# A change to a kernel

A Trainium2 kernel in Tile. Each change is traced through the code before it is run; then its result is given, and at the end why.

## The inputs

From the reference program:

~~~python
kernel_name = 'mk_recurrent_d1_jaxref_r2_9564ea'
_drawn_inputs = setup_inputs
def setup_inputs(seed: int=0):
    np.random.seed(seed)
    _w = jnp.asarray
    def _L0_attn_setup():
        import jax, jax.numpy as jnp
        import numpy as np
        D_MODEL = 1024
        N_HEADS = 16
        HEAD_DIM = D_MODEL // N_HEADS
        SCALE = HEAD_DIM ** (-0.5)
        key = jax.random.key(seed)
        ks = jax.random.split(key, 9)
        B, L, D = (4, 2048, D_MODEL)
        s = 1.0 / np.sqrt(D)
        inp = {'x': jax.random.normal(ks[0], (B, L, D), dtype=jnp.float32)}
        inp['Wq'] = jax.random.normal(ks[1], (D, D), dtype=jnp.float32) * s
        inp['bq'] = jnp.zeros((D,), dtype=jnp.float32)
        inp['Wk'] = jax.random.normal(ks[2], (D, D), dtype=jnp.float32) * s
        inp['bk'] = jnp.zeros((D,), dtype=jnp.float32)
        inp['Wv'] = jax.random.normal(ks[3], (D, D), dtype=jnp.float32) * s
        inp['bv'] = jnp.zeros((D,), dtype=jnp.float32)
        inp['Wo'] = jax.random.normal(ks[4], (D, D), dtype=jnp.float32) * s
        inp['bo'] = jnp.zeros((D,), dtype=jnp.float32)
        return inp
    _L0_attn_in = _L0_attn_setup()
    def _L0_ffn_setup():
        import jax, jax.numpy as jnp
        import numpy as np
        E = 8
        K = 2
        CAP = 256
        H = 1024
        F = 4096
        key = jax.random.key(seed)
        ks = jax.random.split(key, 6)
        inp = {'hidden_states': jax.random.normal(ks[0], (2, 512, H), jnp.float32), 'router_w': jax.random.normal(ks[1], (E, H), jnp.float32) * (0.01 / np.sqrt(H)), 'w1': jax.random.normal(ks[2], (F, H), jnp.float32) * (1.0 / np.sqrt(H)), 'b1': jax.random.normal(ks[3], (F,), jnp.float32) * 0.01, 'w2': jax.random.normal(ks[4], (H, F), jnp.float32) * (1.0 / np.sqrt(F)), 'b2': jax.random.normal(ks[5], (H,), jnp.float32) * 0.01}
        return inp
    _L0_ffn_in = _L0_ffn_setup()
    _d = {'L0_attn_x': _L0_attn_in['x'], 'L0_attn_Wq': _L0_attn_in['Wq'], 'L0_attn_bq': _L0_attn_in['bq'], 'L0_attn_Wk': _L0_attn_in['Wk'], 'L0_attn_bk': _L0_attn_in['bk'], 'L0_attn_Wv': _L0_attn_in['Wv'], 'L0_attn_bv': _L0_attn_in['bv'], 'L0_attn_Wo': _L0_attn_in['Wo'], 'L0_attn_bo': _L0_attn_in['bo'], 'L0_ffn_router_w': _L0_ffn_in['router_w'], 'L0_ffn_w1': _L0_ffn_in['w1'], 'L0_ffn_b1': _L0_ffn_in['b1'], 'L0_ffn_w2': _L0_ffn_in['w2'], 'L0_ffn_b2': _L0_ffn_in['b2']}
    _x0 = _d['L0_attn_x']
    _d['L0_attn_x'] = jax.random.normal(jax.random.fold_in(jax.random.key(seed), 1), (4, 1024, 1024), dtype=_x0.dtype)
    del _x0
    return _d
def setup_inputs(seed=0):
    import zlib
    import numpy as np
    out = dict(_drawn_inputs(seed))
    spreads = {'L0_attn_bq': (0.0, 0.432),
     'L0_attn_bk': (0.0, 0.333),
     'L0_attn_bv': (0.0, 0.1),
     'L0_attn_bo': (0.0, 2.0)}
    factors = {'L0_ffn_b1': 8.0, 'L0_ffn_b2': 8.0}
    for name, (base, spread) in spreads.items():
        noise = np.random.default_rng([zlib.crc32(name.encode()), seed]).standard_normal(out[name].shape)
        drawn = base * np.exp(spread * noise) if base else spread * noise
        out[name] = jnp.asarray(drawn.astype(out[name].dtype))
    for name, factor in factors.items():
        out[name] = (out[name] * factor).astype(out[name].dtype)
    return out
~~~

## The kernel

This version passes the check below. Parts that the changes do not touch are left out, as marked.

~~~python
from contextlib import ExitStack
import concourse.bass as bass
import concourse.tile as tile
from concourse import mybir
from concourse._compat import with_exitstack
from concourse.masks import make_identity, make_upper_triangular
F32 = mybir.dt.float32
F32R = mybir.dt.float32r
BF16 = mybir.dt.bfloat16
I32 = mybir.dt.int32
AF = mybir.ActivationFunctionType
ALU = mybir.AluOpType
AX = mybir.AxisListType
PSUM = bass.MemoryType.PSUM
DRAM = bass.MemoryType.DRAM
P = 128
NT = 4096
D = 1024
NF = 4096
NE = 8
CAP = 256
NSEL = NE * CAP
HEAD = NSEL + CAP
L = 1024
BT = 512
NJ = BT // P
DC = D // P
NQ = 4
SQ = 32
NA = P // SQ
FQ = D // NA
NB = BT // SQ
KC = 2
NK = DC // KC
NC = NT // P
EPS = 1e-5
NXIN = 4
TP = 2 * BT
NP = NSEL // TP
AHEAD = 3
# ... lines 41 to 57 left out
):
    nc = tc.nc
    cp = ctx.enter_context(tc.tile_pool(name="const", bufs=1))
    dp = ctx.enter_context(tc.tile_pool(name="dp", bufs=1, space=DRAM))
    big = ctx.enter_context(tc.tile_pool(name="big", bufs=2))
    early = ctx.enter_context(tc.tile_pool(name="early", bufs=1))
    ht = early.tile([P, 4, BT], F32, name="ht")
    first = ctx.enter_context(ExitStack())
    gone = ctx.enter_context(ExitStack())
    kp = first.enter_context(tc.tile_pool(name="kp", bufs=1))
    wp = first.enter_context(tc.tile_pool(name="wp", bufs=AHEAD))
    tp = first.enter_context(tc.tile_pool(name="tp", bufs=2))
    xp = gone.enter_context(tc.tile_pool(name="xp", bufs=2, side="right"))
    wrp = gone.enter_context(tc.tile_pool(name="wrp", bufs=AHEAD, side="right"))
    trp = first.enter_context(tc.tile_pool(name="trp", bufs=2, space=PSUM))
    mmp = first.enter_context(tc.tile_pool(name="mmp", bufs=4, space=PSUM))
    xnd = dp.tile([nt, D], F32, name="xnd")
    kvs = dp.tile([nt, D], F32, name="kvs")
    lst = dp.tile([nt, 2], I32, name="lst")
    xtd = [dp.tile([7 * 2 * P, 4 * BT], F32, name=f"xtd_{p}") for p in range(NP)]
    ident = kp.tile([P, P], F32, name="ident")
    make_identity(nc, ident)
    tri = kp.tile([P, P], BF16, name="tri")
    make_upper_triangular(nc, tri, val=1.0, diag=True)
    ones_b = kp.tile([P, P], BF16, name="ones_b")
    nc.gpsimd.memset(ones_b, 1.0)
    ones = kp.tile([P, BT], F32, name="ones")
    nc.gpsimd.memset(ones, 1.0)
    mhalf = kp.tile([P, 1], F32, name="mhalf")
    nc.gpsimd.memset(mhalf, -0.5)
    acol = cp.tile([P, 1], F32, name="acol")
    for a in range(NA):
        nc.gpsimd.memset(acol[a * SQ : (a + 1) * SQ], float(a))
    ssum = kp.tile([2 * NE, NE], F32, name="ssum")
# ... lines 92 to 94 left out
    x0 = big.tile([P, 2, NJ, D], F32, tag="xt", name="x0")
    for j in range(NJ):
        nc.sync.dma_start(x0[:, 0, j], x[j * P : (j + 1) * P, :])
    lg = kp.tile([P, NE, NC], F32, name="lg")
    carry = kp.tile([P, 6 * DC], F32, name="carry")[:, :DC]
    def load_piece(src, n):
        wr = wrp.tile([P, DC, P], F32, tag="wr", name=f"wr_{n}")
        nc.sync.dma_start(wr, src)
        return wr
    def split_piece(pool, wr, n):
        ws = pool.tile([P, 2, DC, P], F32R, tag="ws", name=f"ws_{n}")
        split((ws[:, 0], ws[:, 1]), wr)
        return ws
    class Stream:
        def __init__(self, pool, ahead, srcs, name):
            self.pool, self.ahead, self.srcs, self.name = pool, ahead, srcs, name
            self.loaded, self.split, self.used = [], [], 0
        def load(self, upto):
            while len(self.loaded) < min(upto, len(self.srcs)):
                n = f"{self.name}{len(self.loaded)}"
                self.loaded.append(load_piece(self.srcs[len(self.loaded)], n))
        def prepare(self, upto):
            while len(self.split) < min(upto, len(self.srcs)):
                j = len(self.split)
                self.load(j + 1)
                self.split.append(split_piece(self.pool, self.loaded[j], f"{self.name}{j}"))
        def next(self, ahead=None):
            i = self.used
            self.used += 1
            self.prepare(i + (ahead or self.ahead))
            self.load(i + 2 * self.ahead - 1)
            return self.split[i]
    def products(ps, ws, mv, c0=0, c1=BT):
        for k in range(DC):
            nc.tensor.matmul(ps, ws[:, 0, k], mv[:, 0, k, c0:c1], start=k == 0, stop=False)
            nc.tensor.matmul(ps, ws[:, 0, k], mv[:, 1, k, c0:c1], start=False, stop=False)
            nc.tensor.matmul(ps, ws[:, 1, k], mv[:, 0, k, c0:c1], start=False, stop=k == DC - 1)
    def split(dst, src):
        nc.scalar.copy(dst[0], src)
        nc.vector.tensor_tensor(dst[1], src, dst[0].bitcast(F32), ALU.subtract)
    def apart(ins, group):
        tc.declare_no_dep(ins.ins, group=group, reason="rows of their own")
        tc.add_to_no_dep_group(group, ins.ins)
    tasks = []
    def put(items, at=0, every=1):
        for i, stages in enumerate(items):
            for k, stage in enumerate(stages, at + i * every):
                while len(tasks) <= k:
                    tasks.append([])
                if stage:
                    tasks[k].append(stage)
    def step():
        if tasks:
            for t in tasks.pop(0):
                t()
    def finish():
        while tasks:
            step()
    def moments(xin, n):
        st = tp.tile([P, 2, 6], F32, tag="st", name=f"st_{n}")
        for h in range(2):
            nc.vector.bn_stats(st[:, h], xin[:, h * 512 : (h + 1) * 512])
        mv = tp.tile([P, 2], F32, tag="mv", bufs=3, name=f"mv_{n}")
        nc.vector.bn_aggr(mv, st)
        ve = tp.tile([P, 1], F32, tag="ve", bufs=3, name=f"ve_{n}")
        nc.vector.tensor_scalar(ve, mv[:, 1:2], EPS, None, ALU.add)
        r = tp.tile([P, 1], F32, tag="r", bufs=3, name=f"r_{n}")
        nc.gpsimd.tensor_tensor(r, ve, mhalf, ALU.pow)
        return mv, ve, r
    def normed(xin, mv, ve, r, n, xn=None):
        t = tp.tile([P, 1], F32, tag="nt", name=f"nt_{n}")
        nc.vector.scalar_tensor_tensor(t, r, r, ve, ALU.mult, ALU.mult)
        nc.vector.tensor_scalar(t, t, -0.5, 1.5, ALU.mult, ALU.add)
        nc.vector.tensor_tensor(r, r, t, ALU.mult)
        if xn is None:
            xn = xp.tile([P, D], F32, tag="xn", name=f"xn_{n}")
        nc.vector.tensor_scalar(xn, xin, mv[:, 0:1], r, ALU.subtract, ALU.mult)
        return xn
    def by_quarter(rows_ap, r0, n, c0=0, w=FQ):
        return [
            rows_ap[r0 : r0 + n * SQ, a * FQ + c0 : a * FQ + c0 + w].rearrange(
                "(b j) f -> j b f", j=SQ
            )
            for a in range(NA)
        ]
    def part_of(t, a):
        return t[a * SQ : (a + 1) * SQ]
    in_order = [False]
    def in_turn(ins):
        if not in_order[0]:
            tc.keep_in_program_order(ins)
    def turned(dst, g):
        t = nc.vector.transpose(
            dst.rearrange("p c (b j) -> p b c j", j=SQ),
            g.rearrange("p (b c i) -> p b c i", b=NA, i=SQ),
        )
        in_turn(t)
    def columns(xt, c0, c1):
        w = xt.shape[-1]
        return slice(c0 % w, c0 % w + c1 - c0)
    def into_xt(xt, j, pt):
        cols = columns(xt, j * P, (j + 1) * P)
        split((xt[:, 0, :, cols], xt[:, 1, :, cols]), pt)
    def turn_rows(xt, j, g, n):
        pt = trp.tile([P, DC, P], F32, tag="tr", name=f"pt_{n}")
        turned(pt, g)
        into_xt(xt, j, pt)
    def by_chunk(t, order):
        return t.rearrange(f"p ({order} i) -> p a c i", a=NA, c=DC)
    def first_items(xt):
        def item(j):
            t = {}
            xj, nj = x0[:, 0, j], x0[:, 1, j]
            def stats():
                t["m"] = moments(xj, f"0_{j}")
            def turn():
                pt = trp.tile([P, DC, P], F32, tag="tr", name=f"pt_0_{j}")
                for c in range(DC):
                    nc.tensor.transpose(pt[:, c], nj[:, c * P : (c + 1) * P], ident)
                into_xt(xt, j, pt)
            def norm():
                normed(by_chunk(xj, "a c"), *t["m"], f"0_{j}", by_chunk(nj, "c a"))
            return stats, norm, turn
        return [item(j) for j in range(NJ)]
    def prep_item(xt, b, j, store):
# ... lines 220 to 222 left out
        def rows_in():
            t["x"] = xp.tile([P, D], F32, tag="xin", bufs=NXIN, name=f"xin_{n}")
            nc.sync.dma_start(t["x"], x[r0 : r0 + P, :])
        def stats():
            if store:
                nc.sync.dma_start(out[r0 : r0 + P, :], t["x"])
            t["m"] = moments(t["x"], n)
        def norm():
            t["n"] = normed(t["x"], *t["m"], n)
        def norm_out():
            nc.sync.dma_start(xnd[r0 : r0 + P, :], t["n"])
        def norm_in():
            g = xp.tile([P, D], F32, tag="xin", bufs=NXIN, name=f"xg_{n}")
            for a, src in enumerate(by_quarter(xnd, r0, NA)):
                nc.sync.dma_start(part_of(g, a).rearrange("p (b f) -> p b f", b=NA), src)
            t["g"] = g
# ... lines 239 to 242 left out
    def router(xt, b, j0, j1):
        w = (j1 - j0) * P
        cols = columns(xt, j0 * P, j1 * P)
        pl = mmp.tile([P, BT], F32, tag="mm", name=f"pl_{b}_{j0}")[:, :w]
# ... lines 247 to 252 left out
        lt = tp.tile([2 * NE, BT], F32, tag="t512", bufs=5, name=f"lt_{b}_{j0}")
        nc.scalar.copy(lt[:, :w], pl[: 2 * NE])
        def total():
            pr = mmp.tile([P, NJ, NE], F32, tag="mm", name=f"pr_{b}_{j0}")
            for j in range(j1 - j0):
                nc.tensor.matmul(pr[:, j], lt[:, j * P : (j + 1) * P], ssum, start=True, stop=True)
            nc.vector.tensor_copy(
                lg[:, :, b * NJ + j0 : b * NJ + j1],
                pr[:, : j1 - j0].rearrange("p j e -> p e j"),
            )
        return total
    def router_item(xt, b, j0=0, j1=NJ):
        t = {}
        def logits():
            t["total"] = router(xt, b, j0, j1)
        return [logits, lambda: t["total"]()]
    def put_block(xt, b, at, j0=0, j1=NJ, store=True):
        for j, k in zip(range(j0, j1), at):
            put([prep_item(xt, b, j, store)], k)
        put([router_item(xt, b, j0, j1)], at[j1 - j0 - 1] + 8)
    def elu1(ps, bcol, n, w):
        kb = tp.tile([P, BT], F32, tag="t512", bufs=5, name=f"kb_{n}")[:, :w]
        nc.scalar.activation(kb, ps, AF.Identity, bias=bcol)
        ex = tp.tile([P, BT], F32, tag="t512", bufs=5, name=f"ex_{n}")[:, :w]
        nc.vector.tensor_scalar(ex, kb, 0.0, None, ALU.min)
        nc.scalar.activation(ex, ex, AF.Exp)
        step()
        nc.vector.scalar_tensor_tensor(kb, kb, 1.0, ex, ALU.add, ALU.max)
        return kb
    stores = []
    def store_sums(**queue):
        while stores:
            stores.pop(0)(**queue)
    class Part:
        def __init__(self, xt, b, c0=0, c1=BT):
            self.xt, self.b, self.c0, self.c1 = xt, b, c0, c1
            self.w, self.r0 = c1 - c0, b * BT + c0
            self.x0 = columns(xt, c0, c1).start
            self.nb = self.w // SQ
        def chunk(self, e):
            self.n = f"{self.b}_{self.c0}_{e}"
            self.ps = [
                mmp.tile([P, BT], F32, tag="mm", name=f"p{a}_{self.n}")[:, : self.w]
                for a in "kv"
            ]
        def products(self, i, ws, c0=0, c1=None):
            c1 = self.w if c1 is None else c1
            products(self.ps[i][:, c0:c1], ws, self.xt, self.x0 + c0, self.x0 + c1)
        def keys(self, e):
            self.ph = elu1(self.ps[0], bk[:, e : e + 1], self.n, self.w)
        def sums(self, e, end=False):
# ... lines 304 to 307 left out
            ks = tp.tile([P, BT], F32, tag="t512", bufs=5, name=f"ks_{self.n}")[:, :w]
# ... lines 309 to 314 left out
            if c == 0:
                tag, bufs, nb = ("ke", 1, self.nb) if end else ("kr", 2, NB)
                self.rows = kq.tile(
# ... lines 318 to 322 left out
            if c == DC // 2 - 1:
                def store(t=self.rows[:, : self.nb], queue=nc.scalar):
                    for a, dst in enumerate(by_quarter(kvs, r0, self.nb, h * FQ // 2, FQ // 2)):
                        queue.dma_start(dst, part_of(t, a).rearrange("p b c i -> p b (c i)"))
# ... lines 327 to 357 left out
    def routing(rp, ncol):
        def t3(name, dt=F32):
            return rp.tile([P, NE, ncol], dt, name=f"{name}_{ncol}")
        def t2(name, dt=F32):
            return rp.tile([P, ncol], dt, name=f"{name}_{ncol}")
        def over_e(a):
            return a.rearrange("p e c -> p c e")
        def wide(a):
            return a.unsqueeze(1).to_broadcast([P, NE, ncol])
# ... lines 367 to 372 left out
        oh = rp.tile([P, NE, 2, ncol], BF16, name=f"oh_{ncol}")
        ohf = oh.rearrange("p e k c -> p (e k c)")
        keep_on = rp.tile([P, NE, 2 * ncol], F32, name=f"keep_on_{ncol}")
        rank = t3("rank")
        work = rp.tile([P, NE, 2, ncol], F32, name=f"work_{ncol}")
        row = rp.tile([P, ncol, 2], I32, name=f"row_{ncol}")
        slot = t2("slot", I32)
        def constants():
            nc.gpsimd.iota(
                rank, pattern=[[-1, NE], [0, ncol]], base=NE, channel_multiplier=0,
                allow_small_or_imprecise_dtypes=True,
            )
            nc.gpsimd.iota(tid_i, pattern=[[P, ncol]], base=0, channel_multiplier=1)
            nc.gpsimd.tensor_copy(tid, tid_i)
            nc.gpsimd.memset(keep_on, 1.0)
            nc.gpsimd.memset(keep_on[:, :, 0:1], 0.0)
# ... lines 389 to 409 left out
        def places():
            pp = mmp.tile([P, 512], F32, tag="mm", name=f"pp_{ncol}")[:, :w]
            nc.tensor.matmul(pp, tri, ohf, start=True, stop=True)
            pa = mmp.tile([P, 512], F32, tag="mm", name=f"pa_{ncol}")[:, :w]
            nc.tensor.matmul(pa, ones_b, ohf, start=True, stop=True)
            cnt = rp.tile([P, NE], F32, name=f"cnt_{ncol}")
# ... lines 416 to 419 left out
            inc = rp.tile([P, w], F32, name=f"inc_{ncol}")
# ... lines 421 to 435 left out
        def slots():
            p2 = mmp.tile([P, 2, ncol], F32, tag="mm", name=f"p2_{ncol}")
# ... lines 438 to 449 left out
        def scatters():
            for c in range(ncol):
                apart(
                    nc.gpsimd.indirect_dma_start(
                        out=lst,
                        out_offset=bass.IndirectOffsetOnAxis(ap=slot[:, c : c + 1], axis=0),
                        in_=row[:, c],
                        in_offset=None,
                    ),
                    f"lst{ncol}",
                )
        return [constants, best, places, slots, scatters]
    def new_xt(n):
        return big.tile([P, 2, DC, BT], F32R, tag="xt", name=f"xt_{n}")
    class Slots:
        def __init__(self, s):
            self.s = s
            self.it = cp.tile([P, NJ, 2], I32, name=f"it_{s}")
            self.half = cp.tile([P, 2, NJ], I32, name=f"half_{s}")
            self.raw = cp.tile([P, NB, 1], I32, name=f"raw_{s}")
            self.at = cp.tile([P, NB, 1], I32, name=f"at_{s}")
            self.eighth = cp.tile([P, 2, NB], I32, name=f"eighth_{s}")
        def places(self):
            rows_ap = lst[self.s * BT : (self.s + 1) * BT, :]
            for a in range(NA):
                in_turn(
                    nc.gpsimd.dma_start(
                        part_of(self.raw, a),
                        rows_ap[:, 0:1].rearrange("(b j) w -> j b w", j=SQ),
                    )
                )
            in_turn(
                nc.gpsimd.tensor_scalar(self.at, self.raw, float(NA), acol, ALU.mult, ALU.add)
            )
        def load(self):
            rows_ap = lst[self.s * BT : (self.s + 1) * BT, :]
            in_turn(nc.gpsimd.dma_start(self.it, rows_ap.rearrange("(j p) w -> p j w", p=P)))
            for h in range(2):
                nc.gpsimd.tensor_scalar(
                    self.eighth[:, h], self.at[:, :, 0], 2.0, float(h), ALU.mult, ALU.add
                )
                nc.gpsimd.tensor_scalar(
                    self.half[:, h], self.it[:, :, 0], 2.0, float(h), ALU.mult, ALU.add
                )
        def weight(self, j):
            return self.it.bitcast(F32)[:, j, 1:2]
        def quarters(self, g, src, j):
            for b in range(NA):
                gather(
                    g[:, b * FQ : (b + 1) * FQ],
                    src.rearrange("n (a f) -> (n a) f", a=NA),
                    self.at[:, j * NA + b],
                )
        def eighths(self, g, src, h, j):
            for b in range(NA):
                gather(
                    g[:, b * P : (b + 1) * P],
                    src.rearrange("n (a h f) -> (n a h) f", a=NA, h=2),
                    self.eighth[:, h, j * NA + b : j * NA + b + 1],
                )
    def gather(dst, src, idx):
        in_turn(
            nc.gpsimd.indirect_dma_start(
                out=dst,
                out_offset=None,
                in_=src,
                in_offset=bass.IndirectOffsetOnAxis(ap=idx, axis=0),
            )
        )
# ... lines 519 to 521 left out
            def fetch():
                for i in range(2):
                    g[i] = buf(f"g{p}_{j}_{i}")
                    slots[2 * p + i].quarters(g[i], xnd, j)
            def turn():
                for i in range(2):
                    r = buf(f"x{p}_{j}_{i}")
                    turned(r.rearrange("p (c t) -> p c t", c=DC), g[i])
                    v[0, i], v[1, i] = r[:, :BT], r[:, BT:]
            def out_of(i, src):
                o = buf(f"o{p}_{j}_{i}")
                oh = o.bitcast(F32R).rearrange("p (u h k t) -> h p u k t", u=2, h=2, k=2)
                split((oh[0], oh[1]), src.rearrange("p (u k t) -> p u k t", u=2, k=2))
                dst = xtd[p].rearrange("(i u p) (s t) -> i u p s t", i=7, u=2, s=4)[i - 1]
                for u, ou in enumerate(o.rearrange("p (u s t) -> u p s t", u=2, s=4)):
                    nc.gpsimd.dma_start(dst[u, :, :, j * P : (j + 1) * P], ou)
            def plain():
                out_of(1, v[0, 0])
                out_of(2, v[1, 0])
            def sums():
                t = buf(f"t{p}_{j}")
                v["t1"], v["t2"] = t[:, :BT], t[:, BT:]
                nc.vector.tensor_tensor(v["t1"], v[0, 1], v[0, 0], ALU.subtract)
                nc.vector.tensor_tensor(v["t2"], v[1, 1], v["t1"], ALU.subtract)
                out_of(6, v["t2"])
            def sums2():
                nc.vector.tensor_tensor(v[0, 1], v[1, 1], v[0, 1], ALU.subtract)
                nc.vector.tensor_tensor(v[1, 0], v[1, 0], v["t2"], ALU.subtract)
                out_of(7, v[0, 1])
                out_of(5, v["t1"])
            def rest():
                out_of(4, v[1, 0])
                out_of(3, v[1, 1])
            return fetch, turn, plain, sums, sums2, rest
        return [item(j) for j in range(NJ)]
    def kv_srcs(blocks):
        return [w[e] for _ in range(blocks) for e in range(DC) for w in (wk, wv)]
# ... lines 559 to 561 left out
    stream = Stream(wp, AHEAD, srcs, "w")
    stream.load(2)
    bs = cp.tile([P, 3 * DC + NF // P], F32, name="bs")
    nc.sync.dma_start(bs, bias)
    bq, bk, bv = (bs[:, i * DC : (i + 1) * DC] for i in range(3))
    b1 = bs[:, 3 * DC :]
    rw_raw = kp.tile([P, DC, NE], F32, name="rw_raw")
    nc.sync.dma_start(rw_raw, rw)
    rws = kp.tile([P, DC, 2 * NE], F32R, name="rws")
    def store_x0():
        for j in range(NJ):
            nc.sync.dma_start(out[j * P : (j + 1) * P, :], x0[:, 0, j])
    def store_n0(j):
        xn = xp.tile([P, D], F32, tag="xn", name=f"n0_{j}")
        nc.vector.tensor_copy(by_chunk(xn, "a c"), by_chunk(x0[:, 1, j], "c a"))
        nc.sync.dma_start(xnd[j * P : (j + 1) * P, :], xn)
    order = {mybir.EngineType.PE, mybir.EngineType.DVE, mybir.EngineType.Activation}
    kq = first.enter_context(tc.tile_pool(name="kq", bufs=2))
    slots = [Slots(s) for s in range(NSEL // BT)]
    def chosen_items():
        def item(i, j):
            g = xp.tile([P, D], F32, tag="xin", bufs=NXIN, name=f"gx_{i}_{j}")
            def turn():
                turned(
                    work[:, 2 * i : 2 * i + 2, :, j * P : (j + 1) * P].rearrange(
                        "p h c t -> p (h c) t"
                    ),
                    g,
                )
            slots[i].quarters(g, xnd, j)
            return turn
        return [lambda i=i, j=j: item(i, j) for i in range(2) for j in range(NJ)]
    def chosen_sums():
        nc.vector.tensor_tensor(work[:, 2], work[:, 3], work[:, 2], ALU.subtract)
        nc.vector.tensor_tensor(ht, work[:, 2], work[:, 0], ALU.add)
    def left_quarter(dst, src, i, j):
        nc.sync.dma_start(
            dst.rearrange("p m (k f) -> p m k f", k=4),
            src[4 * i : 4 * i + 4, :, 4 * j : 4 * j + 4].rearrange("m p k f -> p m k f"),
        )
    later = {}
    uid = [0]
    def name(n):
        uid[0] += 1
        return f"{n}_{uid[0]}"
    class Unit:
        def __init__(self, side, i):
            pool = later["fu" if (i + 1) % 3 < 2 else "fp"]
            self.t = pool.tile(
                [P, 2, 2 * BT], F32R, tag=f"{side}{(i + 1) % 3}", name=name(side)
            )
        def cast(self, src):
            self.src = src
            shape = dict(a=src.shape[1])
            self.parts = [self.t[:, h].rearrange("p (a f) -> p a f", **shape) for h in range(2)]
            nc.scalar.copy(self.parts[0], src)
        def low(self):
            nc.vector.tensor_tensor(
                self.parts[1], self.src, self.parts[0].bitcast(F32), ALU.subtract
            )
    def by_chunks(t):
        return [t[:, 2 * u : 2 * u + 2] for u in range(2)]
    def by_blocks(t):
        return [t[:, :, u * 2 * P : (u + 1) * 2 * P] for u in range(2)]
    raw = [early.tile([P, 4, BT], F32, name=f"raw_{i}") for i in range(2)]
    begun = {"a": [], "b": []}
    def room_for_units():
        gone.close()
        later["fu"] = ctx.enter_context(
            tc.tile_pool(name="fu", bufs=1, side="right", reuse_waits="tile")
        )
    def first_units():
        for side, parts in (("a", by_blocks(raw[0])), ("b", by_chunks(work[:, 0]))):
            for u in range(2):
                begun[side].append(Unit(side, 2 + u))
                begun[side][u].cast(parts[u])
        for u in range(2):
            for side in "ab":
                begun[side][u].low()
    with tc.manual_schedule(engines=order), tc.tile_pool(name="rp", bufs=1) as rp:
        xt = new_xt("0")
# ... lines 643 to 649 left out
        def router_weights():
            split((rws[:, :, 0:NE], rws[:, :, NE : 2 * NE]), rw_raw)
        xh = None
        for b in range(nhead):
# ... lines 654 to 658 left out
            if b < nhead - 1:
                nxt = new_xt(f"{b + 1}")
                put_block(nxt, b + 1, (0, 1, 2, 4) if b == nhead - 2 else (0, 2, 4, 6))
            if b == nhead - 3 and chead:
                xh = kp.tile([P, 2, DC, BT // 2], F32R, name="xh")
# ... lines 664 to 670 left out
            if b == nhead - 1:
# ... lines 672 to 679 left out
                work = big.tile([P, 4, NK, BT], F32, tag="xt", name="work")
# ... lines 681 to 683 left out
                for at in (16, 18, 19, 20, 22, 23, 25, 26):
                    put([[lambda: turns.pop(0)()]], at=at // half)
                put([[chosen_sums]], at=27 // half)
                put([[sl.places] for sl in slots[2:]], at=28 // half)
                put([[sl.load] for sl in slots], at=28 // half)
                put([[lambda i=i: left_quarter(raw[i], w1, i, 0)] for i in range(2)])
            kv_block(parts, stream, list(turn[2:]) if b == 0 else [], b == nhead - 1)
            if b < nhead - 1:
                xt = nxt
        finish()
    store_sums(queue=nc.gpsimd)
    first.close()
    sp = ctx.enter_context(tc.tile_pool(name="sp", bufs=9, reuse_waits="tile"))
    sp.tile([P, 2 * P], F32, tag="room", bufs=1, name="room")
    fp = ctx.enter_context(tc.tile_pool(name="fp", bufs=1, reuse_waits="tile"))
    later["fp"] = fp
    fps = ctx.enter_context(tc.tile_pool(name="fps", bufs=2, space=PSUM, reuse_waits="tile"))
    bq1, nbq = (cp.tile([P, DC], F32, name=n) for n in ("bq1", "nbq"))
    nc.gpsimd.tensor_scalar(bq1, bq, 1.0, None, ALU.add)
    nc.gpsimd.tensor_scalar(nbq, bq, -1.0, None, ALU.mult)
    PHASES = ("load", "pre", "cast0", "evac", "low0", "add", "cast1", "low1", "post", "raw")
    hooks = {}
    plan = []
    def on(n, phase, f):
        hooks.setdefault((n, phase), []).append(f)
    def quarter(n, pool=fp):
        return pool.tile([P, 4, BT], F32, name=n)
    raw += [quarter(f"raw_{i}") for i in range(2, 5)]
    hid = big.tile([P, 4, NK, BT], F32, tag="xt", name="hid")
    hq = {(i, j): hid[:, 2 * i + j] for i in range(2) for j in range(2)}
    hq["t"] = ht
    yq = {(i, j): work[:, 2 * i + j] for i in range(2) for j in range(2)}
    yq[0] = quarter("y0")
    def small(n):
        return sp.tile([P, D], F32, tag="s4", name=name(n))
    def sub(dst, a, b):
        nc.vector.tensor_tensor(dst, a, b, ALU.subtract)
    def plus(dst, a, b):
        nc.vector.tensor_tensor(dst, a, b, ALU.add)
    def whole(t):
        return t.rearrange("p a f -> p (a f)")
    def of_chunks(t):
        v = t.rearrange("p h (k f) -> p h k f", k=2)
        return lambda h, k, m: v[:, h, k, m * P : (m + 1) * P]
    def of_blocks(t):
        v = t.rearrange("p h (m k f) -> p h m k f", m=4, k=2)
        return lambda h, k, m: v[:, h, m, k]
    def all_chunks(t):
        v = t.rearrange("p h (k f) -> p h k f", k=2)
        return lambda h, k: v[:, h, k]
    def built(n, side, src, halves, view):
        units = plan_at(n)[side]
        plan_at(n)[side + "view"] = view
        if n == 1:
            units.update(enumerate(begun[side]))
            return
        for u in range(2):
            def cast(u=u):
                x = Unit(side, 2 * n + u)
                x.cast(halves(src())[u])
                units[u] = x
            on(n - 1, f"cast{u}", cast)
            on(n - 1, f"low{u}", lambda u=u: units[u].low())
    def fetched(n, p, i):
        units = plan_at(n)["b"]
        def load():
            src = tokens(p, i)
            for u in range(2):
                x = units[u] = Unit("b", 2 * n + u)
                nc.sync.dma_start(flat(x), src[u])
        on(n - 1, "load", load)
        plan_at(n)["bview"] = all_chunks
    def tokens(p, i):
        return xtd[p].rearrange("(i u p) f -> i u p f", i=7, u=2)[i - 1]
    def flat(x):
        return x.t.bitcast(F32).rearrange("p h f -> p (h f)")
    def plan_at(n):
        while len(plan) < n:
            plan.append({"a": {}, "b": {}})
        return plan[n - 1]
    def multiply(n):
        s = plan_at(n)
        if s["first"]:
            s["ps"][0] = fps.tile([P, 4, BT], F32, tag="ps", bufs=2, name=name("ps"))
        ps = s["ps"][0]
# ... lines 769 to 771 left out
        for u, m in order_of:
            a, b = s["aview"](s["a"][u].t), s["bview"](s["b"][u].t)
            for k in range(2):
                for i, (h, l) in enumerate(((0, 0), (0, 1), (1, 0))):
                    nc.tensor.matmul(
                        ps[:, m],
# ... lines 778 to 783 left out
    ROWS = (1, 6, 2, 7, 5, 4, 3)
    COLS = (1, 2, 6, 5, 7, 3, 4)
    def chains(n0, order, groups):
        where = {i: [None] for g in groups for i in g[:1]}
        for g in groups:
            for i in g:
                k = order.index(i)
                plan_at(n0 + 1 + k).update(first=i == g[0], ps=where[g[0]])
    def left_weights(n0, src, view=None):
        q = dict(zip(((0, 0), (1, 0), (1, 1), "t", (0, 1)), raw))
        raw[:] = (q[k] for k in ((0, 0), "t", (1, 0), (1, 1), (0, 1)))
        def load(*keys):
            for key in keys:
                left_quarter(q[key], src, *key)
        if n0:
            on(n0 - 4, "raw", lambda: load((0, 0)))
            on(n0 - 3, "raw", lambda: load((1, 0)))
        on(max(n0 - 2, -1), "raw", lambda: load((1, 1)))
        on(n0 - 1, "raw", lambda: load((0, 1)))
        on(n0, "add", lambda: sub(q["t"], q[0, 0], q[1, 0]))
        on(n0 + 1, "pre", lambda: plus(q[1, 0], q[1, 0], q[1, 1]))
        on(n0 + 1, "pre", lambda: sub(q[0, 0], q[1, 0], q[0, 0]))
        on(n0 + 3, "add", lambda: sub(q[0, 1], q[0, 1], q[0, 0]))
        for k, key in enumerate(((0, 0), (0, 0), (0, 1), "t", (1, 0), (1, 1), (0, 1))):
            built(n0 + 1 + k, "a", lambda key=key: q[key], by_blocks, of_blocks)
    def right_weights(n0, src, ahead=0):
        q = dict(zip(((0, 0), (0, 1), (1, 1), "t", (1, 0)), raw))
        raw[:] = (q[k] for k in ("t", (0, 1), (0, 0), (1, 1), (1, 0)))
        def load(*keys):
            for i, j in keys:
                nc.sync.dma_start(
                    q[i, j].rearrange("p (a k) f -> p a (k f)", a=2),
                    src[j, 2 * i : 2 * i + 2].rearrange("a p k f -> p a (k f)"),
                )
        on(n0 - 4, "raw", lambda: load((0, 0), (0, 1)))
        on(n0 - 3, "raw", lambda: load((1, 1)))
        on(n0 - 1, "raw", lambda: load((1, 0)))
        def t1():
            sub(q["t"], q[0, 1], q[0, 0])
            sub(q[0, 1], q[1, 1], q[0, 1])
        on(n0 - 1 - ahead, "post" if ahead else "add", t1)
        on(n0, "post", lambda: sub(q[0, 0], q[1, 1], q["t"]))
        on(n0 + 5, "add", lambda: sub(q[1, 0], q[1, 0], q[0, 0]))
        for k, key in enumerate(((0, 0), (1, 0), (0, 0), "t", (0, 1), (1, 1), (1, 0))):
            built(n0 + 1 + k, "b", lambda key=key: q[key], by_chunks, all_chunks)
    def left_tokens(n0, h):
        on(n0 + 1, "post", lambda: plus(h["t"], h[0, 1], h[1, 1]))
        on(n0 + 2, "pre", lambda: sub(h[0, 1], h[0, 0], h[0, 1]))
        on(n0 + 2, "pre", lambda: sub(h[0, 0], h["t"], h[0, 0]))
        on(n0 + 4, "add", lambda: sub(h[1, 0], h[1, 0], h[0, 0]))
        for k, key in enumerate(((0, 0), (1, 0), (0, 0), "t", (0, 1), (1, 0), (1, 1))):
            built(n0 + 1 + k, "a", lambda key=key: h[key], by_chunks, of_chunks)
    def right_tokens(n0, p):
        if n0:
            for k, i in enumerate(ROWS):
                fetched(n0 + 1 + k, p, i)
            return
        x = {(i, j): work[:, 2 * j + i] for i in range(2) for j in range(2)}
        t2 = hq["t"]
        on(1, "add", lambda: sub(x[0, 0], x[1, 1], t2))
        on(3, "add", lambda: sub(x[1, 0], x[1, 0], t2))
        keys = {1: (0, 0), 2: (1, 0), 3: (1, 1), 4: (1, 0), 5: (0, 0), 7: (0, 1)}
        for k, i in enumerate(ROWS):
            built(1 + k, "b", lambda i=i: t2 if i == 6 else x[keys[i]], by_chunks, all_chunks)
            def keep(k=k, i=i):
                for u in range(2):
                    nc.sync.dma_start(tokens(p, i)[u], flat(plan_at(1 + k)["b"][u]))
            on(k + 1, "raw", keep)
    def features(n0, p, src, act, then=None):
        h = dict(hq)
        left_weights(n0, src)
        right_tokens(n0, p)
        chains(n0, ROWS, ((1, 2), (6, 7, 4), (5, 3)))
        ps = {k: plan_at(n0 + k)["ps"] for k in range(1, 8)}
        def e1():
            nc.scalar.copy(whole(h[1, 0]), whole(ps[1][0]))
        def more(k, key, base):
            plus(h[key], ps[k][0], h[base])
        def c11():
            act(h[0, 0], ps[3][0], 0, 0)
        def last(k, key, base):
            more(k, key, base)
            act(h[key], h[key], *key)
        if then:
            for k, key, src in (
                (4, (0, 0), ps[3]), (6, (1, 1), None), (7, (1, 0), None), (8, (0, 1), None)
            ):
                on(
                    n0 + k, "add" if src else "post",
                    lambda key=key, src=src: then(h[key], src[0] if src else h[key], *key),
                )
        on(n0 + 2, "evac", e1)
        on(n0 + 3, "evac", lambda: more(2, (0, 1), (1, 0)))
        on(n0 + 4, "evac", c11)
        on(n0 + 5, "evac", lambda: more(4, (1, 1), (1, 0)))
        on(n0 + 6, "evac", lambda: last(5, (1, 1), (1, 1)))
        on(n0 + 7, "evac", lambda: last(6, (1, 0), (1, 0)))
        on(n0 + 8, "evac", lambda: last(7, (0, 1), (0, 1)))
        return h
    def over_blocks(row):
        return row.unsqueeze(1).to_broadcast([P, 4, BT])
    def hidden(n0, p, s):
        def act(dst, src, i, j):
            for m in range(4):
                fc = s * DC + i * 4 + m
                nc.scalar.activation(dst[:, m], src[:, m], AF.Gelu, bias=b1[:, fc : fc + 1])
        return features(n0, p, w1[s * DC : (s + 1) * DC], act)
    def outputs(n0, h, src, ahead=0):
        left_tokens(n0, h)
        right_weights(n0, src, ahead)
        chains(n0, COLS, ((1,), (2,), (6, 7, 4), (5, 3)))
        return {k: plan_at(n0 + k)["ps"] for k in range(1, 8)}
    def ffn_out(n0, h, s, y):
        ps = outputs(n0, h, w2[s])
        new = list(yq) if s == 0 else []
        def first(k, key, j):
            new.remove(key)
            if j is None:
                nc.scalar.copy(whole(y[key]), whole(ps[k][0]))
            else:
                plus(y[key], ps[k][0], over_blocks(y["b"][:, j * BT : (j + 1) * BT]))
        def add(k, key, j):
            if key in new:
                first(k, key, j)
            else:
                plus(y[key], ps[k][0], y[key])
        if s == 0:
            def row():
                y["b"] = small("b2")
                nc.gpsimd.dma_start(y["b"], rows[0:1, :].broadcast_to([P, D]))
            on(n0, "load", row)
        for k, key, j in (
            (1, 0, None), (2, (0, 0), 0), (3, (0, 1), 1), (4, (1, 1), 1), (5, (1, 1), 1),
            (6, (0, 1), 1), (7, (1, 0), 0),
        ):
            on(n0 + k + 1, "evac", lambda k=k, key=key, j=j: add(k, key, j))
    def queries(n0, p):
        kvt = {}
        def fetch(i, j):
            g = kvt["g", i, j] = [small("gk") for _ in range(2)]
            for jj in range(4):
                slots[2 * p + j].eighths(
                    g[jj // 2][:, jj % 2 * BT : (jj % 2 + 1) * BT], kvs, i, jj
                )
        def turn(i, j):
            t = kvt[i, j] = []
            for half in range(2):
                t.append(small("kv"))
                for jj in range(2):
                    turned(
                        t[half].rearrange("p (c f) -> p c f", c=4)[:, :, jj * P : (jj + 1) * P],
                        kvt["g", i, j][half][:, jj * BT : (jj + 1) * BT],
                    )
        def act(dst, src, i, j):
            if dst is src:
                r = [small("ex") for _ in range(2)]
                r = [r[m // 2][:, m % 2 * BT : (m % 2 + 1) * BT] for m in range(4)]
            else:
                r = [dst[:, m] for m in range(4)]
            kvt["r", i, j] = r
            for m in range(4):
                e = 4 * i + m
                nc.scalar.activation(r[m], src[:, m], AF.Relu, bias=nbq[:, e : e + 1], scale=-1.0)
                nc.scalar.activation(r[m], r[m], AF.Exp, scale=-1.0)
        def then(dst, src, i, j):
            for m in range(4):
                e = 4 * i + m
                nc.vector.scalar_tensor_tensor(
                    dst[:, m], src[:, m], bq1[:, e : e + 1], kvt["r", i, j][m], ALU.add, ALU.max
                )
            for half in range(2):
                c = dst[:, :, half * 2 * P : (half + 1) * 2 * P]
                nc.vector.scalar_tensor_tensor(
                    c, c, (D // 16) ** -0.5,
                    kvt[i, j][half].rearrange("p (c f) -> p c f", c=4), ALU.mult, ALU.mult,
                )
        h = features(n0, p, wq, act, then)
        for k, d, key in (
            (-14, 2, (0, 0)), (-12, 2, (1, 1)), (-6, 3, (1, 0)), (1, 2, (0, 1))
        ):
            on(n0 + k, "load", lambda key=key: fetch(*key))
            on(n0 + k + d, "post", lambda key=key: turn(*key))
        return h
    def finals(n0, y, p):
        def total(key):
            plus(y[key], y[key], y[0])
        for k, key in ((2, (0, 0)), (2, (1, 1)), (2, (0, 1)), (4, (1, 0))):
            on(n0 + k, "add", lambda key=key: total(key))
        def silu(key):
            for m in range(4):
                nc.scalar.activation(
                    y[key][:, m], y[key][:, m], AF.Silu, scale=slots[2 * p + key[0]].weight(m)
                )
        for k, key in ((2, (0, 0)), (2, (1, 1)), (3, (0, 1)), (3, (1, 0))):
            on(n0 + 7 + k, "post", lambda key=key: silu(key))
    def result(n0, h, y, p):
        ps = outputs(n0, h, wo[0], 1)
        c = {}
        def row():
            c["b"] = small("bo")
            nc.gpsimd.dma_start(c["b"], rows[1:2, :].broadcast_to([P, D]))
        on(n0, "load", row)
        def pair(t):
            return [x.rearrange("p (m f) -> p m f", m=2) for x in t]
        def e1():
            c[1] = pair([small("e1") for _ in range(2)])
            for half in range(2):
                src = ps[1][0][:, 2 * half : 2 * half + 2]
                plus(c[1][half], src, c["b"][:, BT:].unsqueeze(1).to_broadcast([P, 2, BT]))
            c[0] = y[0]
            plus(c[0], ps[1][0], over_blocks(c["b"][:, :BT]))
        def done(key, parts):
            i, j = key
            for m in range(4):
                src = parts(m)
                apart(
                    nc.gpsimd.indirect_dma_start(
                        out=out.rearrange("n (a f) -> (n a) f", a=2),
                        out_offset=bass.IndirectOffsetOnAxis(
                            ap=slots[2 * p + i].half[:, j, m : m + 1], axis=0
                        ),
                        in_=src,
                        in_offset=None,
                        compute_op=ALU.add,
                    ),
                    "out",
                )
        def c11():
            t = pair([small("c11") for _ in range(2)])
            for half in range(2):
                v = slice(2 * half, 2 * half + 2)
                plus(t[half], ps[2][0][:, v], c[0][:, v])
                nc.vector.tensor_tensor(t[half], t[half], y[0, 0][:, v], ALU.mult)
            done((0, 0), lambda m: t[m // 2][:, m % 2])
        def more(k, key):
            c[key] = h["t" if key == (0, 1) else (0, 1)]
            for half in range(2):
                v = slice(2 * half, 2 * half + 2)
                plus(c[key][:, v], ps[k][0][:, v], c[1][half])
        def last(k, key, base):
            rows_of = range(4) if n0 + k == len(plan) else [slice(0, 4)]
            for v in rows_of:
                plus(c[base][:, v], ps[k][0][:, v], c[base][:, v])
                nc.vector.tensor_tensor(c[base][:, v], c[base][:, v], y[key][:, v], ALU.mult)
            done(key, lambda m: c[base][:, m])
# ... lines 1029 to 1035 left out
    n0 = 0
# ... lines 1037 to 1063 left out
def kernel_body(ctx: ExitStack, tc: tile.TileContext, *args: bass.AP):
    nc = tc.nc
    ip = ctx.enter_context(tc.tile_pool(name="ip", bufs=1))
    leasti = ip.tile([P, 1], I32, name="leasti")
    tile_first_tokens(tc, *args, leasti, HEAD)
    least = nc.values_load(leasti[0:1, 0:1], min_val=0, max_val=NT)
    with tc.If(least < CAP):
        tile_first_tokens(tc, *args, leasti, NT)
_INS = ["x", "wq", "wk", "wv", "w1", "w2", "wo", "rw", "bias", "rows"]
def _laid_out(**a):
    import numpy as np
    def pieces(w):
        o = w.shape[0]
        w = w.reshape(o // P, P, NA, DC, SQ).transpose(0, 2, 4, 3, 1)
        return np.ascontiguousarray(w).reshape(o // P, P, DC, P)
    def columns(b):
        return b.reshape(-1, P).T
    def row_pieces(w):
        o, i = w.shape
        w = w.T.reshape(i // D, NK, KC, P, 2, D // 2)
        return np.ascontiguousarray(w.transpose(0, 4, 1, 3, 2, 5)).reshape(
            i // D, 2, NK, P, DC, P
        )
# ... lines 1087 to 1105 left out
def kernel(**inputs):
# ... lines 1107 to 1111 left out
    args = [
        nc.dram_tensor(
# ... lines 1114 to 1117 left out
    out = nc.dram_tensor("out_0", (NT, D), F32, kind="ExternalOutput").ap()
# ... lines 1119 to 1123 left out
~~~

## The check

Each version is built for the chip and then run in the instruction-level simulator with its race detector on. The run must end, and the outputs must be finite and agree with the reference within bounds. A version can fail by a data race, a semaphore race, a deadlock, NaN or inf, wrong values, a read of memory that it has not written, or a refusal by the build. The simulator fills memory that was never written with NaN and refuses most reads of bytes that still belong to an earlier tile. Tile gives a tile its slot at its first write; tiles of one tag take their slots in the order in which the code first writes them, while other ready work may be reordered; a deadlock over slots is found when the kernel is built.

## Change 1, to the kernel above

~~~diff
--- before.py
+++ after.py
@@ -594,10 +594,11 @@
     def chosen_sums():
         nc.vector.tensor_tensor(work[:, 2], work[:, 3], work[:, 2], ALU.subtract)
         nc.vector.tensor_tensor(ht, work[:, 2], work[:, 0], ALU.add)
-    def left_quarter(dst, src, i, j):
-        nc.sync.dma_start(
+    def left_quarter(dst, src, i, j, queue=nc.sync, **how):
+        queue.dma_start(
             dst.rearrange("p m (k f) -> p m k f", k=4),
             src[4 * i : 4 * i + 4, :, 4 * j : 4 * j + 4].rearrange("m p k f -> p m k f"),
+            **how,
         )
     later = {}
     uid = [0]
@@ -606,10 +607,12 @@
         return f"{n}_{uid[0]}"
     class Unit:
         def __init__(self, side, i):
-            pool = later["fu" if (i + 1) % 3 < 2 else "fp"]
-            self.t = pool.tile(
-                [P, 2, 2 * BT], F32R, tag=f"{side}{(i + 1) % 3}", name=name(side)
-            )
+            place = (i + 1) % 3
+            tag = f"{side}{place}"
+            self.t = later.pop(tag, None)
+            if self.t is None:
+                pool = later["fu" if place < 2 else "fp"]
+                self.t = pool.tile([P, 2, 2 * BT], F32R, tag=tag, name=name(side))
         def cast(self, src):
             self.src = src
             shape = dict(a=src.shape[1])
@@ -693,10 +696,14 @@
         finish()
     store_sums(queue=nc.gpsimd)
     first.close()
-    sp = ctx.enter_context(tc.tile_pool(name="sp", bufs=9, reuse_waits="tile"))
-    sp.tile([P, 2 * P], F32, tag="room", bufs=1, name="room")
     fp = ctx.enter_context(tc.tile_pool(name="fp", bufs=1, reuse_waits="tile"))
     later["fp"] = fp
+    fp.tile([P, 2 * P], F32, name="room")
+    brow = fp.tile([P, D], F32, name="brow")
+    later.update(
+        (f"{side}2", fp.tile([P, 2, 2 * BT], F32R, tag=f"{side}2", name=f"{side}2"))
+        for side in "ab"
+    )
     fps = ctx.enter_context(tc.tile_pool(name="fps", bufs=2, space=PSUM, reuse_waits="tile"))
     bq1, nbq = (cp.tile([P, DC], F32, name=n) for n in ("bq1", "nbq"))
     nc.gpsimd.tensor_scalar(bq1, bq, 1.0, None, ALU.add)
@@ -708,12 +715,15 @@
         hooks.setdefault((n, phase), []).append(f)
     def quarter(n, pool=fp):
         return pool.tile([P, 4, BT], F32, name=n)
-    raw += [quarter(f"raw_{i}") for i in range(2, 5)]
+    y0 = quarter("y0")
+    last_raw = quarter("raw_4")
+    raw += [quarter(f"raw_{i}") for i in range(2, 4)] + [last_raw]
+    sp = ctx.enter_context(tc.tile_pool(name="sp", bufs=8, reuse_waits="tile"))
     hid = big.tile([P, 4, NK, BT], F32, tag="xt", name="hid")
     hq = {(i, j): hid[:, 2 * i + j] for i in range(2) for j in range(2)}
     hq["t"] = ht
     yq = {(i, j): work[:, 2 * i + j] for i in range(2) for j in range(2)}
-    yq[0] = quarter("y0")
+    yq[0] = y0
     def small(n):
         return sp.tile([P, D], F32, tag="s4", name=name(n))
     def sub(dst, a, b):
@@ -791,20 +801,24 @@
                 plan_at(n0 + 1 + k).update(first=i == g[0], ps=where[g[0]])
     def left_weights(n0, src, view=None):
         q = dict(zip(((0, 0), (1, 0), (1, 1), "t", (0, 1)), raw))
-        raw[:] = (q[k] for k in ((0, 0), "t", (1, 0), (1, 1), (0, 1)))
+        raw[:] = (q[k] for k in ((0, 0), (1, 0), "t", (1, 1), (0, 1)))
         def load(*keys):
             for key in keys:
                 left_quarter(q[key], src, *key)
         if n0:
             on(n0 - 4, "raw", lambda: load((0, 0)))
             on(n0 - 3, "raw", lambda: load((1, 0)))
-        on(max(n0 - 2, -1), "raw", lambda: load((1, 1)))
+        on(n0 - 2, "raw", lambda: left_quarter(q["t"], src, 1, 0))
+        on(
+            n0 - 1, "load",
+            lambda: left_quarter(q["t"], src, 1, 1, nc.gpsimd, accum_op=ALU.add),
+        )
         on(n0 - 1, "raw", lambda: load((0, 1)))
-        on(n0, "add", lambda: sub(q["t"], q[0, 0], q[1, 0]))
-        on(n0 + 1, "pre", lambda: plus(q[1, 0], q[1, 0], q[1, 1]))
-        on(n0 + 1, "pre", lambda: sub(q[0, 0], q[1, 0], q[0, 0]))
+        on(n0, "raw", lambda: load((1, 1)))
+        on(n0, "add", lambda: sub(q[1, 0], q[0, 0], q[1, 0]))
+        on(n0 + 1, "pre", lambda: sub(q[0, 0], q["t"], q[0, 0]))
         on(n0 + 3, "add", lambda: sub(q[0, 1], q[0, 1], q[0, 0]))
-        for k, key in enumerate(((0, 0), (0, 0), (0, 1), "t", (1, 0), (1, 1), (0, 1))):
+        for k, key in enumerate(((0, 0), (0, 0), (0, 1), (1, 0), "t", (1, 1), (0, 1))):
             built(n0 + 1 + k, "a", lambda key=key: q[key], by_blocks, of_blocks)
     def right_weights(n0, src, ahead=0):
         q = dict(zip(((0, 0), (0, 1), (1, 1), "t", (1, 0)), raw))
@@ -909,7 +923,7 @@
                 plus(y[key], ps[k][0], y[key])
         if s == 0:
             def row():
-                y["b"] = small("b2")
+                y["b"] = brow
                 nc.gpsimd.dma_start(y["b"], rows[0:1, :].broadcast_to([P, D]))
             on(n0, "load", row)
         for k, key, j in (
@@ -959,7 +973,7 @@
                 )
         h = features(n0, p, wq, act, then)
         for k, d, key in (
-            (-14, 2, (0, 0)), (-12, 2, (1, 1)), (-6, 3, (1, 0)), (1, 2, (0, 1))
+            (-14, 2, (0, 0)), (-12, 2, (1, 1)), (-6, 3, (1, 0)), (1, 3, (0, 1))
         ):
             on(n0 + k, "load", lambda key=key: fetch(*key))
             on(n0 + k + d, "post", lambda key=key: turn(*key))
@@ -980,7 +994,7 @@
         ps = outputs(n0, h, wo[0], 1)
         c = {}
         def row():
-            c["b"] = small("bo")
+            c["b"] = brow
             nc.gpsimd.dma_start(c["b"], rows[1:2, :].broadcast_to([P, D]))
         on(n0, "load", row)
         def pair(t):
~~~

### Trace

1. Hunks in order.
- `left_quarter` gains `queue` and `**how`.
- `Unit.__init__` pops a ready-made tile from `later` by tag before allocating.
- Pool `sp` moves behind `fp` and drops from 9 to 8 slots. `room`, `brow`, `a2` and `b2` become early `fp` tiles.
- `y0` and `raw_4` are created first, and `yq[0] = y0`.
- `left_weights` now builds A10+A11 in `q["t"]` with an accumulating DMA, keeps A00-A10 in `q[1, 0]`, loads (1,1) later and drops the clamp `max(n0 - 2, -1)`.
- The `b2` and `bo` rows both go to `brow`.
- The last `turn` in `queries` moves from +2 to +3.

2. `left_quarter`: existing callers pass four arguments, so they still get `nc.sync` and no keywords. The new caller passes `nc.gpsimd, accum_op=ALU.add`. The Trainium skill's DMA page ties accumulate during DMA to the GpSimd issuer, and this is that issuer. Source is DRAM F32 and destination is SBUF F32, so there is no cast. Runs are 512 floats (2 KiB). There are 128*4 = 512 runs per side, spread over 16 engines, 32 each. No operand rule is broken. The keyword's spelling is a builder matter that no printed line settles.

3. `Unit`: does a popped tile reach a user before it exists? `first_units` makes units 2 and 3, with places (2+1)%3 = 0 and (3+1)%3 = 1. Both take `later["fu"]`, set in `room_for_units`. The first place-2 unit is i=4, built from hooks on n=1, after `later.update`. It pops `a2` or `b2`. Unit 7 is the next place-2 unit; it finds None and allocates tag `a2` in `fp`, whose one slot must wait for the first tile's readers. That is the former rotation, closed by `later.pop(tag, None)`.

4. Space: `sp` was 9*4 KiB + 1 KiB = 37,888 B. Now `sp` is 32,768 B, and `fp` gains `room` 1,024 B and `brow` 4,096 B, again 37,888 B. The other `fp` tiles are only reordered. All printed `fp` tags exist before `sp` opens, so `fp` needs no later growth. This closes with equal totals.

5. Do 8 slots in `sp` starve `queries`? Let q be its n0. Each fetch takes two `gk`, and each turn takes two `kv`.
- At q-12: kv00 (2), gk11 (2), gk00 (2) going; at most 6.
- At q-3: kv00, kv11, gk10, kv10 = 8.
- At q+1 load: kv00, kv11, kv10, gk01 = 8.
- With the old turn at q+3, kv01 would need a ninth slot, because kv00 is read only by `then` at q+4 "add". The new +3 puts the turn at q+4 "post", after that read: kv11, kv10, gk01, kv01 = 8.
- At q+6 evac: kv11, kv10, kv01 and two `ex` = 8. kv11 and `ex` leave in that step's "post".
- At q+7: kv10, kv01, `ex` = 6. At q+8: kv01 and `ex` = 4.

`then` for (0,1) reads kv01 at q+8, after q+4. `e1` and `c11` of `result` are small pairs; their hook times are left out, but `result` starts at its own n0, after the peaks above. No deadlock appears in the count.

6. `brow`: writer one is `row` in `ffn_out` with s == 0; its readers are `first` at n0+3 to n0+8. Writer two is `row` in `result`, read by `e1`. The later hidden chunks add to `y` without the row. If `result` follows the FFN products that feed `y`, the second write is far behind the first readers in program order, and Tile orders it after them by access history. The plan's order is left out, but `finals` and `result` need complete `y`.

7. Algebra in `left_weights`. Old: t = A00-A10, (1,0) = A10+A11, (0,0) = A10+A11-A00, (0,1) = A01-(0,0). New: `sub(q[1, 0], q[0, 0], q[1, 0])` gives A00-A10. The DMA pair gives t = A10+A11. `sub(q[0, 0], q["t"], q[0, 0])` gives the same S2. The key list swaps "t" and (1,0) at positions 4 and 5, so every product gets its old operand. Values agree.

8. Buffer rotation, with right n0' = n0+7. Right (0,0) and (0,1) load at n0+3 "raw" into left (0,0) and left (1,0). Left (1,0) is last read by cast and low for n0+4, in step n0+3 before "raw". Right (1,1) loads at n0+4 "raw" into left "t", last read by low for n0+5 in step n0+4. Right "t" is left (1,1), read for n0+6 in step n0+5 by low1; `t1` with ahead=1 writes it at n0+5 "post", after low1. Back to left with n0'' = n0'+7: "t" is right (1,1), read last in step n0'+5, and the load at n0''-2 "raw" is that step's end. Left (1,1) is right (0,0), last read at n0'+5 "add" and loaded at n0'+7. All reads precede the overwrite in program order.

9. Accumulate ordering: the plain sync load is at n0-2 "raw" and the accumulate at n0-1 "load". The skill's DMA page warns that an accumulate beside another access loses writes unless the first DMA's semaphore is waited for. Both name the same tile `q["t"]`, so Tile records the write-after-write and inserts that wait. The consumer at n0+1 "pre" waits on the accumulate in turn.

10. First block, n0 = 0: the prefetch `left_quarter(raw[i], w1, i, 0)` fills raw_0 and raw_1, so "t" is raw_3. Its base load is registered at (-2, "raw") and the accumulate at (-1, "load"). The old clamp put nothing before -1. Does the driver run step -2? Its lines (1037 to 1063) are left out and the diff does not alter them. The `queries` hooks at -14 do not settle it, because `queries` need not be at n0 = 0. If the driver began at -1, raw_3 would be accumulated onto without a first write, a read of unwritten memory. The printed code does not show that.

11. (1,1) for n0 = 0 loads at (0, "raw") into raw_2 and is cast at step 5. (0,1) still loads at -1 and is subtracted at step 3. Both are written before use.

12. Weighing: slots, rotation, algebra and space all close, the slot count exactly at 8. The riskiest new access is the accumulate into `q["t"]`, closed in the steady state by the plain load at n0-2 and Tile's write ordering. The remaining doubt is whether step -2 runs, which would show as a read of unwritten memory. A pass is forecast, with that doubt kept.

Verdict before the run: it passes the check (chance of passing: 62 in 100).

### Result

The version passed the check.

## Why change 1 passed

A near version deadlocked:

~~~text
DeadlockException: Deadlock detected!
Tile kv_331_8248 (needed by I-8249, InstStreamTranspose from kernel.py::187) is waiting for a slot of tag 's4' of pool 'sp' (bufs=8); all of that tag's slots are held by gk_318_8067, gk_319_8068, kv_254_7184, kv_255_7187, kv_264_7314, kv_265_7317, kv_301_7820, kv_302_7823.
Tile ps_337_8330 (needed by I-8331, InstMatmult from kernel.py::786) is waiting for a slot of tag 'ps' of pool 'fps' (bufs=2); all of that tag's slots are held by ps_315_8014, ps_322_8125.
Tile a_341_8387 (needed by I-8388, InstTensorCopy from kernel.py::620) is waiting for a slot of tag 'a0' of pool 'fu' (bufs=1); all of that tag's slots are held by a_335_8308.
[cut]
~~~

From that version to this one:

~~~diff
--- before.py
+++ after.py
@@ -974,5 +974,5 @@
         h = features(n0, p, wq, act, then)
         for k, d, key in (
-            (-14, 2, (0, 0)), (-12, 2, (1, 1)), (-6, 3, (1, 0)), (1, 2, (0, 1))
+            (-14, 2, (0, 0)), (-12, 2, (1, 1)), (-6, 3, (1, 0)), (1, 3, (0, 1))
         ):
             on(n0 + k, "load", lambda key=key: fetch(*key))
~~~

The tightest place is tag `s4` of pool `sp`, cut from 9 to 8 slots. After the last `fetch` in `queries`, at `n0 + 1` counted from its own `n0`, three `kv` pairs and the `gk` pair of (0,1) are live: 3*2 + 2 = 8. The (0,0) pair is freed only by its read in `then`, hooked by `(4, (0, 0), ps[3])` at `n0 + 4`, phase "add".

The near version turns at 1 + 2 = `n0 + 3`, "post", before that read. Its message shows exactly this: `kv_331_8248`, needed by an InstStreamTranspose, waits while all 8 slots are held by `gk_318`, `gk_319` and six `kv` tiles. Likely `kv_254` and `kv_255` are the (0,0) pair; the message prints no keys.

`(1, 3, (0, 1))` moves the turn to `n0 + 4`, "post". `PHASES` puts "add" before "post", so the read is issued before the new tile is requested. With 9 slots the old turn could fit: half 0 took the ninth, and its turns then released the first `gk`.

`brow` also keeps the `b2` and `bo` rows out of `s4`. The rule, a tile waits while all slots of its tag are held, comes from the message and the stated slot rule. The deadlock stops the build.

On a chip. No chip run of this version is shown, and a pass in the simulator leaves that open.

The trace in hindsight. The forecast was right. Step 5 decided it: it counted the eight live tiles, found that the old turn would need a ninth, and named the read at `n0 + 4` "add" that frees the (0,0) pair. The near version's message confirms that count.

Step 5's remark about `e1` and `c11` rests on left-out hook times, and step 6's order of FFN and `result` on a left-out plan. Step 10 left open whether the driver runs step -2. The pass settles that the first block's base load is issued before the accumulate, since raw_3 would otherwise be read unwritten. It also settles that `accum_op` is an accepted keyword, left open in step 2.

To carry over. When a pool loses a slot and a turn is moved, list the live tiles of that tag at the turn's phase and, if they fill all its slots, check that the last read of one of them stands earlier in the issue order than the new tile's first write.
